# A change to a kernel

A Trainium2 kernel in Tile for eight cores. Each change is traced through the code before it is run; then its result is given, and at the end why.

## The inputs

From the reference program:

~~~python
kernel_name = 'mk_conv_preact_d2_conv_nhwc768_r4_8c146f'
_drawn_inputs = setup_float32
def setup_float32(seed: int=0):
    np.random.seed(seed)
    _w = jnp.asarray
    def _rec_inputs():
        import jax
        import jax.numpy as jnp
        _gk = jax.random.key(0)
        x = -0.0001538 + 1 * jax.random.normal(jax.random.fold_in(_gk, 1), (8, 32, 32, 192), jnp.float32)
        return x
    x = _rec_inputs()
    def _L0_conv_setup():
        import jax, jax.numpy as jnp
        import numpy as np
        DIM = 192
        NUM_HEADS = 12
        key = jax.random.key(0)
        k1, k2, k3 = jax.random.split(key, 3)
        x = jax.random.normal(k1, (8, 32, 32, DIM), dtype=jnp.float32)
        lim_qkv = float(np.sqrt(6.0 / (DIM + 3 * DIM)))
        lim_o = float(np.sqrt(6.0 / (DIM + DIM)))
        w_qkv = jax.random.uniform(k2, (DIM, 3 * DIM), jnp.float32, -lim_qkv, lim_qkv)
        w_o = jax.random.uniform(k3, (DIM, DIM), jnp.float32, -lim_o, lim_o)
        return {'x': x, 'w_qkv': w_qkv, 'w_o': w_o}
    _L0_conv_all = _L0_conv_setup()
    _L0_conv_in = {k: v for k, v in _L0_conv_all.items() if k in ('w_qkv', 'w_o')}
    del _L0_conv_all
    def _L1_conv_setup():
        import jax, jax.numpy as jnp
        import numpy as np
        DIM = 192
        NUM_BLOCKS = 4
        BLOCK = DIM // NUM_BLOCKS
        SCALE = 0.02
        def _block_mul(t, w):
            return jnp.einsum('...bd,bdk->...bk', t, w)
        key = jax.random.key(0)
        ks = jax.random.split(key, 7)
        x = jax.random.normal(ks[0], (8, 16, 16, DIM), dtype=jnp.float32)
        w1 = SCALE * jax.random.normal(ks[1], (2, NUM_BLOCKS, BLOCK, BLOCK), dtype=jnp.float32)
        b1 = SCALE * jax.random.normal(ks[2], (2, NUM_BLOCKS, BLOCK), dtype=jnp.float32)
        w2 = SCALE * jax.random.normal(ks[3], (2, NUM_BLOCKS, BLOCK, BLOCK), dtype=jnp.float32)
        b2 = SCALE * jax.random.normal(ks[4], (2, NUM_BLOCKS, BLOCK), dtype=jnp.float32)
        lim = 1.0 / np.sqrt(DIM)
        bias_w = jax.random.uniform(ks[5], (DIM, DIM), minval=-lim, maxval=lim, dtype=jnp.float32)
        bias_b = jax.random.uniform(ks[6], (DIM,), minval=-lim, maxval=lim, dtype=jnp.float32)
        return {'x': x, 'w1': w1, 'b1': b1, 'w2': w2, 'b2': b2, 'bias_w': bias_w, 'bias_b': bias_b}
    _L1_conv_all = _L1_conv_setup()
    _L1_conv_in = {k: v for k, v in _L1_conv_all.items() if k in ('w1', 'b1', 'w2', 'b2', 'bias_w', 'bias_b')}
    del _L1_conv_all
    return {'x': x, 'L0_conv_w_qkv': _L0_conv_in['w_qkv'], 'L0_conv_w_o': _L0_conv_in['w_o'], 'L1_conv_w1': _L1_conv_in['w1'], 'L1_conv_b1': _L1_conv_in['b1'], 'L1_conv_w2': _L1_conv_in['w2'], 'L1_conv_b2': _L1_conv_in['b2'], 'L1_conv_bias_w': _L1_conv_in['bias_w'], 'L1_conv_bias_b': _L1_conv_in['bias_b']}
def setup_float32(seed=0):
    import zlib
    import numpy as np
    out = dict(_drawn_inputs(seed))
    spreads = {}
    factors = {'L1_conv_w1': 3.392, 'L1_conv_b1': 8.0, 'L1_conv_w2': 2.739}
    for name, (base, spread) in spreads.items():
        noise = np.random.default_rng([zlib.crc32(name.encode()), seed]).standard_normal(out[name].shape)
        drawn = base * np.exp(spread * noise) if base else spread * noise
        out[name] = jnp.asarray(drawn.astype(out[name].dtype))
    for name, factor in factors.items():
        out[name] = (out[name] * factor).astype(out[name].dtype)
    return out
def setup_inputs():
    return {k: jnp.asarray(v).astype(jnp.bfloat16) for k, v in setup_float32(0).items()}
~~~

## The kernel

This version passes the check below.

~~~python
from collections import deque
import contextlib
import ml_dtypes
import numpy as np
import concourse.bass as bass
import concourse.tile as tile
from concourse import mybir
from concourse.libnrt import PhysicalAddress, get_dma_mask_from_physical, logical_to_physical_core_id
BF = mybir.dt.bfloat16
F32 = mybir.dt.float32
U32 = mybir.dt.uint32
ACT = mybir.ActivationFunctionType
ALU = mybir.AluOpType
RG = [list(range(8))]
PIECES = [(0, 2), (2, 3), (3, 4)]
def input_shard_spec():
    return {"x": (("core_a", "core_b", "hbm"), None, None, None)}
def _consts():
    p = np.arange(128)[:, None]
    a = np.arange(4)[None, :]
    tok = p * 4 + a
    h, w = tok // 32, tok % 32
    ke = np.arange(272)
    kh = np.concatenate([2 * (ke // 17), 2 * (ke // 17) + 1])
    kw = np.concatenate([ke % 17, ke % 17])
    th = 2 * np.pi * ((h[:, :, None] * kh + w[:, :, None] * kw) % 32) / 32.0
    fwd = np.concatenate([np.cos(th), -np.sin(th)], axis=2) / 32.0
    c = np.where((kw == 0) | (kw == 16), 1.0, 2.0) / 32.0
    thi = th.transpose(2, 1, 0).reshape(544, 512)
    ire = c[:, None] * np.cos(thi)
    iim = -c[:, None] * np.sin(thi)
    inv = np.zeros((128, 9, 512))
    for par in range(2):
        o = 272 * par
        for j in range(2):
            inv[:, 4 * par + j] = ire[o + j * 128:o + (j + 1) * 128]
            inv[:, 4 * par + 2 + j] = iim[o + j * 128:o + (j + 1) * 128]
        inv[64 * par:64 * par + 16, 8] = ire[o + 256:o + 272]
        inv[64 * par + 32:64 * par + 48, 8] = iim[o + 256:o + 272]
    bf = ml_dtypes.bfloat16
    ident = np.eye(128).astype(bf)
    g = np.kron(np.eye(16), np.ones((6, 6)) / 6144.0).astype(np.float32)
    return fwd.astype(bf), inv.astype(bf), ident, g
def kernel(tc, ins, outs):
    nc = tc.nc
    x = ins["x"]
    out = outs[0]
    fwd_np, inv_np, id_np, g_np = _consts()
    fwd_d = nc.inline_tensor(fwd_np, name="c_fwd")
    inv_d = nc.inline_tensor(inv_np, name="c_inv")
    id_d = nc.inline_tensor(id_np, name="c_id")
    g_d = nc.inline_tensor(g_np, name="c_g")
    V, S, P, T = nc.vector, nc.scalar, nc.gpsimd, nc.tensor
    W, NCH = 256, 4
    with contextlib.ExitStack() as es:
        es.enter_context(tc.manual_schedule(engines={mybir.EngineType.PE}))
        cst = es.enter_context(tc.sbuf_pool(name="cst", bufs=1))
        ppool = es.enter_context(tc.sbuf_pool(name="pp", bufs=8))
        wk = es.enter_context(tc.sbuf_pool(name="wk", bufs=2))
        xs = cst.tile([128, 8, 192], BF, name="xs")
        xsv = xs[:].rearrange("p (a s) c -> p s a c", s=2)
        xv = x[:, :, :, :].flatten().rearrange("(s p a c) -> s p a c", s=2, p=128, a=4)
        nc.sync.dma_start(out=xsv[:, 0], in_=xv[0])
        nc.scalar.dma_start(out=xsv[:, 1], in_=xv[1])
        ident = cst.tile([128, 128], BF, name="ident")
        nc.sync.dma_start(out=ident[:], in_=id_d[:, :])
        wqkv = cst.tile([96, 2, 576], BF, name="wqkv")
        nc.scalar.dma_start(out=wqkv[:], in_=ins["L0_conv_w_qkv"][:, :].rearrange("(a p) n -> p a n", p=96))
        gm = cst.tile([96, 96], F32, name="gm")
        nc.sync.dma_start(out=gm[:], in_=g_d[:, :])
        wo = cst.tile([96, 2, 192], BF, name="wo")
        nc.sync.dma_start(out=wo[:], in_=ins["L0_conv_w_o"][:, :].rearrange("(a p) n -> p a n", p=96))
        bw = cst.tile([96, 2, 192], BF, name="bw")
        nc.sync.dma_start(out=bw[:], in_=ins["L1_conv_bias_w"][:, :].rearrange("(a p) n -> p a n", p=96))
        w1bd = cst.tile([96, 2, 3, 96], BF, name="w1bd")
        w2bd = cst.tile([96, 2, 2, 96], BF, name="w2bd")
        wqp = cst.tile([96, 2, 12, 32], BF, name="wqp")
        wkp = cst.tile([96, 2, 12, 32], BF, name="wkp")
        V.memset(wkp[:].bitcast(U32), 0)
        V.memset(wqp[:].bitcast(U32), 0)
        ones = cst.tile([128, 1], BF, name="ones")
        V.memset(ones[:], 1.0)
        warm = cst.tile([128, 512], BF, name="warm")
        P.memset(warm[:].bitcast(U32), 0)
        P.memset(w1bd[:].bitcast(U32), 0)
        P.memset(w2bd[:].bitcast(U32), 0)
        for hf in range(2):
            for b in range(2):
                sl = slice(48 * b, 48 * b + 48)
                nc.sync.dma_start(out=w1bd[sl, hf, 0:2, sl], in_=ins["L1_conv_w1"][:, 2 * hf + b, :, :].rearrange("r d k -> d r k"))
                nc.sync.dma_start(out=w2bd[sl, hf, :, sl], in_=ins["L1_conv_w2"][:, 2 * hf + b, :, :].rearrange("r d k -> d r k"))
        b1 = cst.tile([96, 2, 2], BF, name="b1")
        b2c = cst.tile([96, 2, 2], BF, name="b2c")
        for hf in range(2):
            nc.sync.dma_start(out=b1[:, :, hf:hf + 1], in_=ins["L1_conv_b1"][:, 2 * hf:2 * hf + 2, :].rearrange("r b k -> (b k) r").unsqueeze(2))
            nc.sync.dma_start(out=b2c[:, :, hf:hf + 1], in_=ins["L1_conv_b2"][:, 2 * hf:2 * hf + 2, :].rearrange("r b k -> (b k) r").unsqueeze(2))
        brow = cst.tile([97, 2, 2, 96], BF, name="brow")
        nc.sync.dma_start(out=brow[96:97, :, :, :], in_=ins["L1_conv_b2"][:, :, :].rearrange("r (h b) k -> h r (b k)", h=2).unsqueeze(0))
        bbrow = cst.tile([97, 192], BF, name="bbrow")
        nc.sync.dma_start(out=bbrow[96:97, :], in_=ins["L1_conv_bias_b"][:].unsqueeze(0))
        fwd = cst.tile([128, 4, 1088], BF, name="fwd")
        inv = cst.tile([128, 9, 512], BF, name="inv")
        for t in range(0, 4, 2):
            nc.sync.dma_start(out=fwd[:, t:t + 2, :], in_=fwd_d[:, t:t + 2, :])
        nc.sync.dma_start(out=inv[:], in_=inv_d[:, :, :])
        for hf in range(2):
            P.tensor_copy(wkp[:, hf, :, 0:16], wqkv[:, hf, 192:384].rearrange("p (h d) -> p h d", h=12))
        for hf in range(2):
            P.tensor_copy(wqp[:, hf, :, 0:16], wqkv[:, hf, 0:192].rearrange("p (h d) -> p h d", h=12))
        vaug = cst.tile([128, 8, 12, 17], BF, name="vaug")
        V.memset(vaug[:, :, :, 16:17], 1.0)
        mhalf = cst.tile([96, 2], F32, name="mhalf")
        P.memset(mhalf[:], -0.5)
        xT = cst.tile([96, 2, 1024], BF, name="xT")
        xn = cst.tile([96, 2, 1024], BF, name="xn")
        qT = cst.tile([128, 3, 1024], BF, name="qT")
        kT = cst.tile([128, 3, 1024], BF, name="kT")
        x1 = cst.tile([128, 8, 192], BF, name="x1")
        x1T = cst.tile([97, 2, 1024], BF, name="x1T")
        P.memset(x1T[96:97, :, :].bitcast(U32), 0x3F803F80)
        r1 = cst.tile([97, 2, 560], BF, name="r1")
        i1 = cst.tile([96, 2, 560], BF, name="i1")
        P.memset(r1[0:96, :, 544:560], 0.0)
        P.memset(r1[96:97, :, :].bitcast(U32), 0x3F803F80)
        P.memset(i1[:, :, 544:560], 0.0)
        sums = cst.tile([96, 2, 2, NCH], F32, name="sums")
        def rstd_from(gs, name):
            var = wk.tile([96, 2, 1], F32, name=f"var{name}", bufs=1)
            V.tensor_tensor(var[:], gs[:, :, 0:1], gs[:, :, 0:1], ALU.mult)
            V.tensor_tensor(var[:], gs[:, :, 1:2], var[:], ALU.subtract)
            V.tensor_scalar(var[:], var[:], 0.0, 1e-5, ALU.max, ALU.add)
            rs = wk.tile([96, 2], F32, name=f"rs{name}", bufs=1)
            P.tensor_tensor(rs[:], var[:].rearrange("p a b -> p (a b)"), mhalf[:], ALU.pow)
            return rs
        def qk_proj(dst, wp, g, c0, c1, ps, eng):
            n = c1 - c0
            for hf in range(2):
                T.matmul(ps[:, 0:n], wp[:, hf, 4 * g:4 * g + 4, :].rearrange("p h d -> p (h d)"), xn[:, hf, c0:c1], start=hf == 0, stop=hf == 1)
            if eng == 0:
                V.tensor_copy(dst[:, g, c0:c1], ps[:, 0:n])
            else:
                S.copy(dst[:, g, c0:c1], ps[:, 0:n])
        with tc.psum_pool(name="ps0", bufs=1) as ps0:
            wm = ps0.tile([128, 512], F32, name="wm")
            for _ in range(7):
                T.matmul(wm[:], warm[:, 0:128], warm[:], start=True, stop=True)
            xTp = [ps0.tile([96, 1024], BF, name=f"xTp{hf}") for hf in range(2)]
            xsq = wk.tile([128, 8, 192], BF, name="xsq", bufs=1)
            sv = xsq[:].rearrange("p (a s) c -> p s a c", s=2)
            V.tensor_tensor(sv[:, 0], xsv[:, 0], xsv[:, 0], ALU.mult)
            V.tensor_tensor(sv[:, 1], xsv[:, 1], xsv[:, 1], ALU.mult)
            stp = ps0.tile([96, 2, 2], F32, name="stp")
            us = [0, 2, 4, 6, 1, 3, 5, 7]
            for i, u in enumerate(us):
                for hf in range(2):
                    T.transpose(xTp[hf][:, u * 128:(u + 1) * 128], xs[:, u, hf * 96:(hf + 1) * 96], ident[:])
            for i, u in enumerate(us):
                for hf in range(2):
                    cs = slice(hf * 96, (hf + 1) * 96)
                    T.matmul(stp[:, hf, 0:1], xs[:, u, cs], ones[:], start=i == 0 and hf == 0, stop=False, skip_group_check=True)
                    T.matmul(stp[:, hf, 1:2], xsq[:, u, cs], ones[:], start=False, stop=i == 7 and hf == 1, skip_group_check=True)
            st1 = wk.tile([96, 2, 2], F32, name="st1", bufs=1)
            V.tensor_copy(st1[:], stp[:])
            gp = ps0.tile([96, 2, 2], F32, name="gp")
            T.matmul(gp[:].rearrange("p a b -> p (a b)"), gm[:], st1[:].rearrange("p a b -> p (a b)"), start=True, stop=True)
            gs1 = wk.tile([96, 2, 2], F32, name="gs1", bufs=1)
            V.tensor_copy(gs1[:], gp[:])
            rs1 = rstd_from(gs1, "1")
            for c in range(2):
                for hf in range(2):
                    sl = slice(c * 512, (c + 1) * 512)
                    S.copy(xT[:, hf, sl], xTp[hf][:, sl])
            for c in range(2):
                for hf in range(2):
                    sl = slice(c * 512, (c + 1) * 512)
                    V.tensor_scalar(xn[:, hf, sl], xT[:, hf, sl], gs1[:, hf, 0:1], rs1[:, hf:hf + 1], ALU.subtract, ALU.mult)
            for _ in range(5):
                T.matmul(wm[:], warm[:, 0:128], warm[:], start=True, stop=True)
            qk_proj(kT, wkp, 0, 0, 512, ps0.tile([128, 512], F32, name="k0a"), 0)
            qk_proj(qT, wqp, 0, 0, 256, ps0.tile([128, 512], F32, name="q0a"), 1)
            qk_proj(kT, wkp, 0, 512, 1024, ps0.tile([128, 512], F32, name="k0b"), 0)
        part = cst.tile([96, 2, 4, 272], F32, name="part")
        pbf = cst.tile([96, 2, 4, 272], BF, name="pbf")
        xf = cst.tile([96, 2, 4, 272], BF, name="xf")
        w2cr = cst.tile([97, 2, 192], BF, name="w2cr")
        w2ci = cst.tile([96, 2, 192], BF, name="w2ci")
        bwT = cst.tile([96, 2, 192], BF, name="bwT")
        b1f = cst.tile([96, 2, 2], F32, name="b1f")
        psA = es.enter_context(tc.psum_pool(name="psA", bufs=1, reuse_waits="tile"))
        psM = es.enter_context(tc.psum_pool(name="psM", bufs=1, reuse_waits="tile"))
        def mbank(k):
            pool, tag = ((psM, "m"), (psA, "av"))[k]
            return pool.tile([128, 512], F32, name="mb", tag=tag)
        def v_proj(tp, k):
            ps = mbank(k)[:, 0:384].rearrange("p (t n) -> p t n", t=2)
            for i in range(2):
                t = 2 * tp + i
                for hf in range(2):
                    T.matmul(ps[:, i, :], xn[:, hf, t * 128:(t + 1) * 128], wqkv[:, hf, 384:576], start=hf == 0, stop=hf == 1)
            V.tensor_copy(vaug[:, 2 * tp:2 * tp + 2, :, 0:16], ps.rearrange("p t (h d) -> p t h d", h=12))
        def setup_w2(hf):
            def run():
                tp = psM.tile([96, 2, 96], BF, name="w2t", tag="m")
                for r in range(2):
                    T.transpose(tp[:, r, :], w2bd[:, hf, r, :], ident[0:96, 0:96])
                w2t = wk.tile([96, 2, 96], BF, name="w2ts", bufs=2)
                V.tensor_copy(w2t[:], tp[:])
                setup_state[hf] = w2t
            def run2():
                w2t = setup_state[hf]
                pp = psM.tile([97, 3, 96], F32, name="w2p", tag="m")
                T.matmul(pp[0:96, 0, :], w2t[:, 0, :], w2bd[:, hf, 1, :], start=True, stop=True)
                T.matmul(pp[0:96, 1, :], w2t[:, 1, :], w2bd[:, hf, 1, :], start=True, stop=True)
                T.matmul(pp[96:97, 2, :], b2c[:, 0, hf:hf + 1], w2bd[:, hf, 1, :], start=True, stop=True)
                V.tensor_copy(w2cr[0:96, hf, 0:96], w2bd[:, hf, 0, :])
                V.tensor_copy(w2cr[0:96, hf, 96:192], pp[0:96, 0, :])
                V.tensor_scalar(w2ci[:, hf, 0:96], w2bd[:, hf, 1, :], -1.0, None, ALU.mult)
                V.tensor_tensor(w2ci[:, hf, 96:192], w2bd[:, hf, 0, :], pp[0:96, 1, :], ALU.subtract)
                V.tensor_copy(w2cr[96:97, hf, 0:96], brow[96:97, hf, 0, :])
                V.tensor_tensor(w2cr[96:97, hf, 96:192], pp[96:97, 2, :], brow[96:97, hf, 1, :], ALU.add)
            return [run, run2]
        setup_state = {}
        def setup_misc():
            V.tensor_scalar(w1bd[:, :, 2, :], w1bd[:, :, 1, :], -1.0, None, ALU.mult)
            V.tensor_copy(b1f[:], b1[:])
            bp = psM.tile([96, 2, 192], BF, name="bwt", tag="m")
            for ci in range(2):
                for oi in range(2):
                    T.transpose(bp[:, ci, oi * 96:(oi + 1) * 96], bw[:, oi, ci * 96:(ci + 1) * 96], ident[0:96, 0:96])
            V.tensor_copy(bwT[:], bp[:])
        banks = [(c, g, kp, j) for c in range(NCH) for g in range(3) for kp in range(4) for j in range(4)]
        tiles = [banks[i:i + 3] for i in range(0, len(banks), 3)]
        NT = len(tiles)
        ptiles = []
        avp = {}
        fills = deque()
        def post_norm(c):
            av = avp[c][:, 0:408].rearrange("p (q h d) -> p q h d", q=2, h=12)
            rc = wk.tile([128, 2, 12, 1], F32, name="rc")
            V.reciprocal(rc[:], av[:, :, :, 16:17])
            at = wk.tile([128, 2, 192], BF, name="at")
            V.tensor_tensor(at[:].rearrange("p q (h d) -> p q h d", h=12), av[:, :, :, 0:16], rc[:].broadcast_to([128, 2, 12, 16]), ALU.mult)
            return at
        def post_tr(c, at):
            atp = psM.tile([96, 2, W], BF, name="atp", tag="m")
            for hf in range(2):
                for q in range(2):
                    T.transpose(atp[:, hf, q * 128:(q + 1) * 128], at[:, q, hf * 96:(hf + 1) * 96], ident[:])
            aT = wk.tile([96, 2, W], BF, name="aT")
            V.tensor_copy(aT[:], atp[:])
            return aT
        def post_x1(c, aT, k=0):
            xp = mbank(k)[:, 0:384].rearrange("p (q n) -> p q n", q=2)
            for q in range(2):
                for hf in range(2):
                    T.matmul(xp[:, q, :], aT[:, hf, q * 128:(q + 1) * 128], wo[:, hf, :], start=hf == 0, stop=hf == 1)
            V.tensor_tensor(x1[:, 2 * c:2 * c + 2, :], xp, xs[:, 2 * c:2 * c + 2, :], ALU.add)
            xeo = wk.tile([128, 2, 192], BF, name="xeo")
            V.tensor_tensor(xeo[:, 0, :], x1[:, 2 * c, :], x1[:, 2 * c + 1, :], ALU.add)
            V.tensor_tensor(xeo[:, 1, :], x1[:, 2 * c, :], x1[:, 2 * c + 1, :], ALU.subtract)
            return xeo
        def post_x1T(c, aT, k=0):
            xtp = mbank(k)[0:96, :].rearrange("p (o w) -> p o w", o=2)
            for oh in range(2):
                for hf in range(2):
                    T.matmul(xtp[:, oh, :], wo[:, hf, oh * 96:(oh + 1) * 96], aT[:, hf, :], start=hf == 0, stop=hf == 1)
            cs = slice(c * W, (c + 1) * W)
            for oh in range(2):
                V.scalar_tensor_tensor(x1T[0:96, oh, cs], xtp[:, oh, :], 0.0, xT[:, oh, cs], ALU.add, ALU.add, accum_out=sums[:, oh, 0, c:c + 1])
            for oh in range(2):
                sq = wk.tile([96, W], BF, name="sqs")
                if c == NCH - 1:
                    S.activation(sq[:], x1T[0:96, oh, cs], ACT.Square, accum_out=sums[:, oh, 1, c:c + 1])
                else:
                    V.scalar_tensor_tensor(sq[:], x1T[0:96, oh, cs], 0.0, x1T[0:96, oh, cs], ALU.add, ALU.mult, accum_out=sums[:, oh, 1, c:c + 1])
        def post_dft(c, xeo, hf, f):
            dp = psM.tile([96, 272], F32, name="dp", tag="m")
            T.matmul(dp[:], xeo[:, f % 2, hf * 96:(hf + 1) * 96], fwd[:, c, f * 272:(f + 1) * 272], start=True, stop=True)
            if c == 0:
                V.tensor_copy(part[:, hf, f, :], dp[:])
            else:
                dst = pbf if c == NCH - 2 else part
                V.tensor_tensor(dst[:, hf, f, :], dp[:], part[:, hf, f, :], ALU.add)
        def queue_post(c, at):
            st = {}
            fills.append(lambda: st.update(aT=post_tr(c, at)))
            fills.append(lambda: st.update(xeo=post_x1(c, st["aT"])))
            fills.append(lambda: post_x1T(c, st["aT"]))
            for hf in range(2):
                for f in range(4):
                    fills.append(lambda hf=hf, f=f: post_dft(c, st["xeo"], hf, f))
        with tc.psum_pool(name="psS", bufs=2, reuse_waits="tile") as psS:
            def emit_scores(i):
                ps = psS.tile([128, 3, 512], F32, name="sps", tag="s")
                for k in range(2):
                    for b, (c, g, kp, j) in enumerate(tiles[i]):
                        r = slice(32 * j, 32 * j + 16)
                        kt = 2 * kp + k
                        T.matmul(ps[:, b, k * W:(k + 1) * W], kT[r, g, kt * 128:(kt + 1) * 128], qT[r, g, c * W:(c + 1) * W], start=True, stop=True, tile_position=(32 * j, 0))
                pt = ppool.tile([128, 3, 2, W], BF, name="pt", tag="pt")
                S.activation(pt[:].rearrange("p a k w -> p (a k w)"), ps[:].rearrange("p a w -> p (a w)"), ACT.Exp, scale=0.25)
                ptiles.append(pt)
            def emit_av(i):
                pt = ptiles[i]
                for b, (c, g, kp, j) in enumerate(tiles[i]):
                    first = (g, kp, j) == (0, 0, 0)
                    if first:
                        avp[c] = mbank(1)
                    av = avp[c][:, 0:408].rearrange("p (q h d) -> p q h d", q=2, h=12)
                    h = 4 * g + j
                    for k in range(2):
                        kt = 2 * kp + k
                        for q in range(2):
                            T.matmul(av[:, q, h, :], pt[:, b, k, q * 128:(q + 1) * 128], vaug[:, kt, h, :],
                                     start=first and k == 0 and q == 0, stop=(g, kp, j) == (2, 3, 3) and k == 1 and q == 1, skip_group_check=True)
                    if (g, kp, j) == (2, 3, 3):
                        at = post_norm(c)
                        if c < NCH - 1:
                            queue_post(c, at)
                        else:
                            last["at"] = at
            last = {}
            early = {
                0: [lambda: v_proj(0, 0), lambda: v_proj(1, 1)],
                1: [lambda: v_proj(2, 0), lambda: v_proj(3, 1)],
                2: [lambda: qk_proj(kT, wkp, 1, 0, 512, mbank(0), 0), lambda: qk_proj(kT, wkp, 1, 512, 1024, mbank(1), 0)],
                3: [lambda: qk_proj(qT, wqp, 1, 0, 512, mbank(0), 0)],
            }
            for (d, w, g, c0) in [(kT, wkp, 2, 0), (kT, wkp, 2, 512), (qT, wqp, 2, 0), (qT, wqp, 0, 256), (qT, wqp, 0, 512), (qT, wqp, 1, 512), (qT, wqp, 2, 512)]:
                c1 = 512 if c0 < 512 else 1024
                fills.append(lambda d=d, w=w, g=g, c0=c0, c1=c1: qk_proj(d, w, g, c0, c1, mbank(0), 0))
            fills.append(setup_misc)
            for hf in range(2):
                fills.extend(setup_w2(hf))
            nav = 0
            for i in range(NT):
                emit_scores(i)
                for fn in early.get(i, []):
                    fn()
                if i >= 4:
                    n = 0
                    while nav <= i - 2 and n < 2:
                        emit_av(nav)
                        nav += 1
                        n += 1
                    if fills:
                        fills.popleft()()
            while fills:
                fills.popleft()()
            while nav < NT:
                emit_av(nav)
                nav += 1
        pid = nc.sync.partition_id()
        rcv, ys = [], []
        for (a0, a1) in PIECES:
            ys.append(cst.tile([128, 2, a1 - a0, 192], BF, name=f"y{a0}"))
            rcv.append(cst.tile([128, 7, 2, a1 - a0, 192], BF, name=f"rcv{a0}"))
            P.memset(rcv[-1][:].bitcast(U32), 0)
        psT = es.enter_context(tc.psum_pool(name="psT", bufs=6, reuse_waits="tile"))
        def tbank():
            return psT.tile([128, 512], F32, name="tb", tag="t")
        c = NCH - 1
        dps = {}
        pieces = [(hf, f) for f in (0, 2, 1, 3) for hf in range(2)]
        for (hf, f) in pieces[:6]:
            dps[hf, f] = tbank()
            T.matmul(dps[hf, f][0:96, 0:272], ident[0:96, 0:96], pbf[:, hf, f, :], start=True, stop=False)
        aT = post_tr(c, last["at"])
        xeo = post_x1(c, aT, 1)
        post_x1T(c, aT, 0)
        w1s = cst.tile([96, 2, 3, 96], BF, name="w1s")
        bwTs = cst.tile([97, 2, 192], BF, name="bwTs")
        n_ev = [0]
        def dft_last(hf, f):
            T.matmul(dps[hf, f][0:96, 0:272], xeo[:, f % 2, hf * 96:(hf + 1) * 96], fwd[:, c, f * 272:(f + 1) * 272], start=False, stop=True)
            lo = 1 if f == 0 else 0
            (S.copy if n_ev[0] % 2 else V.tensor_copy)(xf[:, hf, f, lo:], dps[hf, f][0:96, lo:272])
            if f == 0:
                V.tensor_copy(dc[:, hf, :], dps[hf, f][0:96, 0:1])
            n_ev[0] += 1
        dc = wk.tile([96, 2, 1], F32, name="dc", bufs=1)
        for (hf, f) in pieces[:6]:
            dft_last(hf, f)
        for (hf, f) in pieces[6:]:
            dps[hf, f] = tbank()
            T.matmul(dps[hf, f][0:96, 0:272], ident[0:96, 0:96], pbf[:, hf, f, :], start=True, stop=False)
            dft_last(hf, f)
        gp2 = mbank(1)[0:96, 0:16]
        T.matmul(gp2, gm[:], sums[:].rearrange("p a b c -> p (a b c)"), start=True, stop=True)
        gs2 = wk.tile([96, 2, 2], F32, name="gs2", bufs=1)
        V.tensor_reduce(gs2[:].rearrange("p a b -> p (a b)"), gp2.rearrange("p (ab c) -> p ab c", c=NCH), mybir.AxisListType.X, ALU.add)
        rs2 = rstd_from(gs2, "2")
        for hf in range(2):
            V.tensor_scalar(w1s[:, hf, :, :], w1bd[:, hf, :, :], rs2[:, hf:hf + 1], None, ALU.mult)
        V.scalar_tensor_tensor(xf[:, :, 0, 0:1], gs2[:, :, 0:1], -32.0, dc[:], ALU.mult, ALU.add)
        mneg = wk.tile([96, 2], BF, name="mneg", bufs=1)
        V.tensor_scalar(mneg[:], gs2[:, :, 0:1].rearrange("p a b -> p (a b)"), -1.0, None, ALU.mult)
        for hf in range(2):
            V.tensor_scalar(bwTs[0:96, hf, :], bwT[:, hf, :], rs2[:, hf:hf + 1], None, ALU.mult)
        def mlp1(par, hf):
            fs = slice(272 * par, 272 * par + 272)
            rp = tbank()[0:96, 0:272]
            T.matmul(rp, w1s[:, hf, 0, :], xf[:, hf, par, :], start=True, stop=False)
            T.matmul(rp, w1s[:, hf, 2, :], xf[:, hf, 2 + par, :], start=False, stop=True)
            S.activation(r1[0:96, hf, fs], rp, ACT.Relu, bias=b1f[:, 0, hf:hf + 1])
            ip = tbank()[0:96, 0:272]
            T.matmul(ip, w1s[:, hf, 1, :], xf[:, hf, par, :], start=True, stop=False)
            T.matmul(ip, w1s[:, hf, 0, :], xf[:, hf, 2 + par, :], start=False, stop=True)
            V.tensor_scalar(i1[:, hf, fs], ip, b1f[:, 1, hf:hf + 1], 0.0, ALU.add, ALU.max)
        Y = cst.tile([128, 9, 192], BF, name="Y")
        def mlp2(par, j):
            fs = slice(272 * par + j * 128, 272 * par + (j + 1) * 128)
            yp = tbank()[:, 0:384].rearrange("p (h n) -> p h n", h=2)
            for hf in range(2):
                T.matmul(yp[:, hf, :], r1[:, hf, fs], w2cr[:, hf, :], start=True, stop=False)
                T.matmul(yp[:, hf, :], i1[:, hf, fs], w2ci[:, hf, :], start=False, stop=True)
            ypv = yp.rearrange("p h (r c) -> p h r c", r=2)
            S.copy(Y[:, 4 * par + j, :].rearrange("p (h c) -> p h c", h=2), ypv[:, :, 0, :])
            V.tensor_copy(Y[:, 4 * par + 2 + j, :].rearrange("p (h c) -> p h c", h=2), ypv[:, :, 1, :])
        def mlp2_rest():
            yp = tbank()[:, 0:192].rearrange("p (h c) -> p h c", h=2)
            for par in range(2):
                fs = slice(272 * par + 256, 272 * par + 288)
                for ri in range(2):
                    q = 64 * par + 32 * ri
                    for hf in range(2):
                        T.matmul(yp[q:q + 32, hf, :], r1[:, hf, fs], w2cr[:, hf, 96 * ri:96 * ri + 96], start=True, stop=False, tile_position=(0, q))
                        T.matmul(yp[q:q + 32, hf, :], i1[:, hf, fs], w2ci[:, hf, 96 * ri:96 * ri + 96], start=False, stop=True, tile_position=(0, q))
            S.copy(Y[:, 8, :].rearrange("p (h c) -> p h c", h=2), yp)
        bx = cst.tile([128, 4, 2, 192], F32, name="bx")
        def bias_tile(a):
            bp = tbank()[:, 0:384].rearrange("p (s n) -> p s n", s=2)
            for s in range(2):
                ts = slice((2 * a + s) * 128, (2 * a + s + 1) * 128)
                T.matmul(bp[:, s, :], x1T[0:96, 0, ts], bwTs[0:96, 0, :], start=True, stop=False)
                T.matmul(bp[:, s, :], x1T[0:97, 1, ts], bwTs[0:97, 1, :], start=False, stop=True)
            V.tensor_tensor(bx[:, a, :, :], bp, x1[:, 2 * a:2 * a + 2, :], ALU.add)
        mlp1(0, 0)
        mlp1(0, 1)
        rowp = mbank(0)
        for hf in range(2):
            T.matmul(rowp[96:97, 0:192], mneg[:, hf:hf + 1], bwTs[0:96, hf, :], start=hf == 0, stop=hf == 1)
        V.tensor_tensor(bwTs[96:97, 1, :], rowp[96:97, 0:192], bbrow[96:97, :], ALU.add)
        mlp1(1, 0)
        mlp1(1, 1)
        mlp2(0, 0)
        mlp2(0, 1)
        bias_tile(0)
        mlp2(1, 0)
        mlp2(1, 1)
        mlp2_rest()
        def inv_tile(a):
            pi, (a0, a1) = next((i, pc) for i, pc in enumerate(PIECES) if pc[0] <= a < pc[1])
            ts = slice(a * 128, (a + 1) * 128)
            ep, op = tbank()[:, 0:192], tbank()[:, 0:192]
            for par, ps in ((0, ep), (1, op)):
                for j in range(4):
                    T.matmul(ps, inv[:, 4 * par + j, ts], Y[:, 4 * par + j, :], start=j == 0, stop=False)
                q = slice(64 * par, 64 * par + 64)
                T.matmul(ps, inv[q, 8, ts], Y[q, 8, :], start=False, stop=True, tile_position=(64 * par, 0))
            esb = wk.tile([128, 192], F32, name="esb")
            S.copy(esb[:], ep)
            sd = wk.tile([128, 2, 192], F32, name="sd")
            V.tensor_tensor(sd[:, 0, :], op, esb[:], ALU.add)
            V.tensor_tensor(sd[:, 1, :], esb[:], op, ALU.subtract)
            V.tensor_tensor(ys[pi][:, :, a - a0, :], sd[:], bx[:, a, :, :], ALU.add)
        for a in range(4):
            inv_tile(a)
            if a < 3:
                bias_tile(a + 1)
        ov = out[:, :, :, :].flatten().rearrange("(r s p a c) -> p r s a c", r=8, s=2, p=128, a=4)
        NP = len(PIECES)
        with tc.collective(replica_groups=RG, shared_outs=[r[:] for r in rcv], sems=NP) as cc:
            for arm in tc.SwitchCoreId([mybir.EngineType.Pool]):
                rank = arm.logical % 8
                base = arm.logical - rank
                p0 = logical_to_physical_core_id(base, arm.node_id_4)
                if rank:
                    pa = PhysicalAddress.from_phys(p0, node_id=arm.node_id_4)
                    mask = get_dma_mask_from_physical(int(arm) % 128, p0)
                    for i in range(NP):
                        cc.remote_dma(rcv[i][:, rank - 1].rearrange("p s a c -> p (s a c)"), ys[i][:].rearrange("p s a c -> p (s a c)"),
                                      remote_sem=cc.sems[i], pid=pa.pnc, routing_id=pa.rid, dma_engine_mask=mask)
                else:
                    cc.wait_entry_barrier(synchronizes=[r[:] for r in rcv])
                    tot = sum(bin(get_dma_mask_from_physical(logical_to_physical_core_id(base + r, arm.node_id_4), p0)).count("1") for r in range(1, 8))
                    for i in range(NP):
                        cc.wait_inc(cc.sems[i], tot, acquire=[rcv[i][:]])
            for i, (a0, a1) in enumerate(PIECES):
                for s in range(2):
                    nc.sync.dma_start(out=ov[:, 0, s, a0:a1, :], in_=ys[i][:, s], cond=pid == 0)
            for i, (a0, a1) in enumerate(PIECES):
                for s in range(2):
                    nc.sync.dma_start(out=ov[:, 1:8, s, a0:a1, :], in_=rcv[i][:, :, s], cond=pid == 0)
~~~

## The check

Each version is built for the chip and then run in the instruction-level simulator with its race detector on. The run must end, and the outputs must be finite and agree with the reference within bounds. A version can fail by a data race, a semaphore race, a deadlock, NaN or inf, wrong values, a read of memory that it has not written, or a refusal by the build. The simulator fills memory that was never written with NaN and refuses most reads of bytes that still belong to an earlier tile. Tile gives a tile its slot at its first write; tiles of one tag take their slots in the order in which the code first writes them, while other ready work may be reordered; a deadlock over slots is found when the kernel is built.

## Change 1, to the kernel above

~~~diff
--- before.py
+++ after.py
@@ -107,7 +107,8 @@
             P.tensor_copy(wkp[:, hf, :, 0:16], wqkv[:, hf, 192:384].rearrange("p (h d) -> p h d", h=12))
         for hf in range(2):
             P.tensor_copy(wqp[:, hf, :, 0:16], wqkv[:, hf, 0:192].rearrange("p (h d) -> p h d", h=12))
-        vaug = cst.tile([128, 8, 12, 17], BF, name="vaug")
+        vaug = cst.tile([128, 8, 12, 32], BF, name="vaug")
+        V.memset(vaug[:, :, :, 16:32].bitcast(U32), 0)
         V.memset(vaug[:, :, :, 16:17], 1.0)
         mhalf = cst.tile([96, 2], F32, name="mhalf")
         P.memset(mhalf[:], -0.5)
@@ -232,14 +233,21 @@
         tiles = [banks[i:i + 3] for i in range(0, len(banks), 3)]
         NT = len(tiles)
         ptiles = []
-        avp = {}
+        avp, ots, otp = {}, {}, {}
         fills = deque()
+        def post_otr(c, g, k=0):
+            if g == 0:
+                otp[c] = (psM, "m")[0].tile([128, 2, 3, 128], BF, name="otp", tag="m")
+            for q in range(2):
+                T.transpose(otp[c][:, q, g, :], ots[c, g][:, q * 128:(q + 1) * 128], ident[:])
         def post_norm(c):
-            av = avp[c][:, 0:408].rearrange("p (q h d) -> p q h d", q=2, h=12)
+            for g in range(3):
+                post_otr(c, g)
+            ov_ = otp[c][:].rearrange("p q g (j d) -> p q (g j) d", d=32)
             rc = wk.tile([128, 2, 12, 1], F32, name="rc")
-            V.reciprocal(rc[:], av[:, :, :, 16:17])
+            V.reciprocal(rc[:], ov_[:, :, :, 16:17])
             at = wk.tile([128, 2, 192], BF, name="at")
-            V.tensor_tensor(at[:].rearrange("p q (h d) -> p q h d", h=12), av[:, :, :, 0:16], rc[:].broadcast_to([128, 2, 12, 16]), ALU.mult)
+            V.tensor_tensor(at[:].rearrange("p q (h d) -> p q h d", h=12), ov_[:, :, :, 0:16], rc[:].broadcast_to([128, 2, 12, 16]), ALU.mult)
             return at
         def post_tr(c, at):
             atp = psM.tile([96, 2, W], BF, name="atp", tag="m")
@@ -281,9 +289,10 @@
             else:
                 dst = pbf if c == NCH - 2 else part
                 V.tensor_tensor(dst[:, hf, f, :], dp[:], part[:, hf, f, :], ALU.add)
-        def queue_post(c, at):
+        def queue_post(c):
             st = {}
-            fills.append(lambda: st.update(aT=post_tr(c, at)))
+            fills.append(lambda: st.update(at=post_norm(c)))
+            fills.append(lambda: st.update(aT=post_tr(c, st["at"])))
             fills.append(lambda: st.update(xeo=post_x1(c, st["aT"])))
             fills.append(lambda: post_x1T(c, st["aT"]))
             for hf in range(2):
@@ -302,24 +311,24 @@
                 ptiles.append(pt)
             def emit_av(i):
                 pt = ptiles[i]
+                groups = []
                 for b, (c, g, kp, j) in enumerate(tiles[i]):
-                    first = (g, kp, j) == (0, 0, 0)
-                    if first:
-                        avp[c] = mbank(1)
-                    av = avp[c][:, 0:408].rearrange("p (q h d) -> p q h d", q=2, h=12)
-                    h = 4 * g + j
+                    if not groups or groups[-1][0] != (c, g):
+                        groups.append(((c, g), []))
+                    groups[-1][1].append((b, kp, j))
+                for (c, g), units in groups:
+                    if units[0][1:] == (0, 0):
+                        avp[c, g] = mbank(1)
                     for k in range(2):
-                        kt = 2 * kp + k
-                        for q in range(2):
-                            T.matmul(av[:, q, h, :], pt[:, b, k, q * 128:(q + 1) * 128], vaug[:, kt, h, :],
-                                     start=first and k == 0 and q == 0, stop=(g, kp, j) == (2, 3, 3) and k == 1 and q == 1, skip_group_check=True)
-                    if (g, kp, j) == (2, 3, 3):
-                        at = post_norm(c)
-                        if c < NCH - 1:
-                            queue_post(c, at)
-                        else:
-                            last["at"] = at
-            last = {}
+                        for b, kp, j in units:
+                            kt = 2 * kp + k
+                            T.matmul(avp[c, g][32 * j:32 * j + 32, 0:W], vaug[:, kt, 4 * g + j, :], pt[:, b, k, :],
+                                     start=kt == 0, stop=kt == 7, tile_position=(0, 32 * j))
+                    if units[-1][1:] == (3, 3):
+                        ots[c, g] = wk.tile([128, W], BF, name="ot", bufs=6)
+                        V.tensor_copy(ots[c, g][:], avp[c, g][:, 0:W])
+                        if g == 2 and c < NCH - 1:
+                            queue_post(c)
             early = {
                 0: [lambda: v_proj(0, 0), lambda: v_proj(1, 1)],
                 1: [lambda: v_proj(2, 0), lambda: v_proj(3, 1)],
@@ -365,7 +374,7 @@
         for (hf, f) in pieces[:6]:
             dps[hf, f] = tbank()
             T.matmul(dps[hf, f][0:96, 0:272], ident[0:96, 0:96], pbf[:, hf, f, :], start=True, stop=False)
-        aT = post_tr(c, last["at"])
+        aT = post_tr(c, post_norm(c))
         xeo = post_x1(c, aT, 1)
         post_x1T(c, aT, 0)
         w1s = cst.tile([96, 2, 3, 96], BF, name="w1s")
~~~

### Trace

1. The diff, hunk by hunk.
   - `vaug` goes from 17 to 32 columns per head, with a zero memset of 16:32 as U32 before the memset of column 16 to 1.0.
   - `ots` and `otp` are new dicts; `post_otr` puts bf16 transposes into a psM tag "m" tile; `post_norm` reads that tile instead of `avp[c]`.
   - `queue_post` loses `at` and gains one fill per chunk.
   - `emit_av` groups units by (c, g), takes `mbank(1)` per (c, g), swaps stationary and moving operands, writes 32-partition strips, and copies the bank to `ot` (wk, 6 buffers).
   - The tail calls `post_norm(c)` before `post_tr`.

2. `vaug` bytes. Columns 0:16 come from `v_proj`, `vaug[:, 2 * tp:2 * tp + 2, :, 0:16]`, for tp 0..3, so kt 0..7. Columns 16:32 come from the zero memset, and column 16 then from 1.0. Both memsets are on Vector and overlap; Tile tracks the WAW pair, so the ones land last. The U32 view of 16:32 starts at byte 32 of a 64-byte row, covers 32 bytes, and every outer step is a multiple of 4 bytes, so it is aligned and whole. The other U32 bitcasts keep the last dimension whole, while this one is a slice with a gap after it; nothing printed shows the bitcast needing more than an even innermost run. That leaves a small residue.

3. The new matmul: stationary `vaug[:, kt, 4 * g + j, :]` is [128, 32], moving `pt[:, b, k, :]` is [128, 256], output `avp[c, g][32 * j:32 * j + 32, 0:W]` is [32, 256] fp32, 1024 bytes in one bank. Contraction is over the 128 keys of kt, which is the partition axis of both: `pt` partitions came from `kT[..., kt*128:...]` as score columns, `vaug` partitions from tokens of tile kt. The tile position (0, 32j) matches the output's start partition; `mlp2_rest` prints positions up to (0, 96) with 32-column operands as well. Legal.

4. Do the four strips' accumulation groups damage one another? For one (c, g), `start=kt == 0` fires once per j, while other strips' groups are open in the same bank. The Trainium skill's PSUM page gives the zero region on trn2 as the bank times the quadrants the matmul writes, and states that groups in different quadrants of one bank are independent. Strip j is exactly quadrant j, so a start in j=1 leaves j=0's bits set. Column tiles may also share a bank. The call drops `skip_group_check=True`; a check that follows the zero region sees four separate regions, each with one start and one stop. No printed line shows a coarser check.

5. Unit order by hand. Tile 0 holds (0,0,0,j) for j=0,1,2: k=0 gives kt=0 for the three strips with start, k=1 gives kt=1. Tile 1 holds j=3 of kp=0, then kp=1 j=0,1: with k=0, strip 3 gets kt=0 (start) and strips 0, 1 get kt=2; with k=1, strip 3 gets kt=1 and strips 0, 1 get kt=3. No strip sees kt=0 after another of its own kt. A (c, g) has 16 banks, so tile 5 holds banks 15, 16, 17: (0,0,3,3), then (0,1,0,0) and (0,1,0,1). `groups` splits it into two. The first ends with `units[-1][1:] == (3, 3)` and is copied; the second begins with `units[0][1:] == (0, 0)` and takes a new bank. Tile 63 ends at (3,2,3,3). Each strip gets eight matmuls; all 128 partitions of columns 0:256 are written before `V.tensor_copy(ots[c, g][:], avp[c, g][:, 0:W])`.

6. Tag "av", one slot. The second group of tile 5 waits for Vector to read the first bank. That copy depends on earlier PE matmuls and a free `ot` slot only. The early `mbank(1)` users run at i=0..2, ahead of `emit_av` at i>=4. In the tail, `post_x1(c, aT, 1)` and `gp2` come after the last copy. No cycle there.

7. Can `ot` run out? Six slots hold two chunks; chunk c+2's g=0 copy needs `post_norm(c)` already issued on PE. Fills start with 7+1+4=12 entries, popped from i=4 to i=15. `nav` catches up: i=4 emits tiles 0, 1; i=5 emits 2, 3; from i=6 one per trip, tile i-2. Tile 15, the end of c=0, runs at i=17, and the queue is empty then, so `post_norm(0)` pops on that same trip. The chunk now queues 1+1+1+1+8=12 fills, ending at i=28. Chunk 1 ends at tile 31, i=33; chunk 2 at tile 47, i=49, done by i=60. Chunk 2's first copy, at the end of bank 111 (tile 37, i=39), is far after i=17. Chunk 3's `ot` tiles reuse chunk 1's slots, freed by the transposes of i=33. Closed.

8. Tag "m", one slot. `post_norm` writes `otp` with six transposes, then Vector reads it twice. The next "m" tile, `atp`, follows in the next fill and needs `at`, which needs only those reads. In the tail `post_norm(3)` comes first, then `atp`. The six preceding `tbank` matmuls read `pbf`, written at c=2. No reversed order.

9. Transposes. `otp` is [128, 2, 3, 128] bf16, 1536 bytes, within one bank. Input `ots[c, g][:, q*128:...]` is [128, 128] bf16 and output is bf16 of unit step and even length starting on 4-byte boundaries, the form in which each element lands at its own address. Partition 32j+d becomes column 32j+d, so `p q g (j d) -> p q (g j) d` yields head 4g+j, matching `4 * g + j`. Column 16 is the sum of exponentials. The Vector reads take one PSUM input each, at bf16 alignment.

10. Precision. Numerators and denominators are now rounded to bf16 before the division, about 2^-9 each; `at` was bf16 already, and accumulation is still fp32 in PSUM. The effect reaches x1 through `wo` and a residual. It should stay small beside existing bf16 rounding.

11. Names. `last["at"]` is gone from both its writer and its reader, and no `last` lookup remains. `avp` is keyed (c, g) everywhere. `queue_post(c)` binds its own c and `st["at"]` is set one fill before its use. SBUF grows by 2880 bytes for `vaug` and 3072 for `ot`, small against the big tiles printed.

12. Weighing. No fault was followed to a failure. The riskiest new access is the concurrent groups in one bank, closed by `tile_position=(0, 32 * j)` with each output on its own quadrant. Residual doubts are the sliced bitcast, a stricter group check, and the extra rounding. The forecast is a pass.

Verdict before the run: it passes the check (chance of passing: 83 in 100).

### Result

The version passed the check.

## Why change 1 passed

A near version deadlocked:

~~~text
concourse.bass_interp.DeadlockException: Deadlock detected!
Tile mb_445 (needed by I-447, InstMatmult from kernel.py::324) is waiting for a slot of tag 'av' of pool 'psA' (bufs=1); all of that tag's slots are held by mb_375.
If the tiles on a line above must be live at the same time, raise bufs= for their tag or give some of them another tag.
Core 0, ins I-448, InstMatmult from kernel.py::324 deadlocked waiting for instruction I-447, InstMatmult from kernel.py::324 to start in instruction I-448
Core 0, ins I-449, InstMatmult from kernel.py::324 deadlocked waiting for instruction I-448, InstMatmult from kernel.py::324 to start in instruction I-449
[cut]
~~~

From that version to this one:

~~~diff
--- before.py
+++ after.py
@@ -312,18 +312,18 @@
             def emit_av(i):
                 pt = ptiles[i]
+                groups = []
                 for b, (c, g, kp, j) in enumerate(tiles[i]):
-                    if (kp, j) == (0, 0):
+                    if not groups or groups[-1][0] != (c, g):
+                        groups.append(((c, g), []))
+                    groups[-1][1].append((b, kp, j))
+                for (c, g), units in groups:
+                    if units[0][1:] == (0, 0):
                         avp[c, g] = mbank(1)
-                    if (kp, j) == (3, 3):
-                        done = (c, g)
-                    else:
-                        done = None
-                for k in range(2):
-                    for b, (c, g, kp, j) in enumerate(tiles[i]):
-                        kt = 2 * kp + k
-                        T.matmul(avp[c, g][32 * j:32 * j + 32, 0:W], vaug[:, kt, 4 * g + j, :], pt[:, b, k, :],
-                                 start=kt == 0, stop=kt == 7, tile_position=(0, 32 * j))
-                for b, (c, g, kp, j) in enumerate(tiles[i]):
-                    if (kp, j) == (3, 3):
+                    for k in range(2):
+                        for b, kp, j in units:
+                            kt = 2 * kp + k
+                            T.matmul(avp[c, g][32 * j:32 * j + 32, 0:W], vaug[:, kt, 4 * g + j, :], pt[:, b, k, :],
+                                     start=kt == 0, stop=kt == 7, tile_position=(0, 32 * j))
+                    if units[-1][1:] == (3, 3):
                         ots[c, g] = wk.tile([128, W], BF, name="ot", bufs=6)
                         V.tensor_copy(ots[c, g][:], avp[c, g][:, 0:W])
~~~

The weakest place is a tile that holds units of two (c, g) pairs while tag "av" of psA has one slot. A pair has 16 units and a tile has 3, so tile 5 holds (0,0,3,3), (0,1,0,0) and (0,1,0,1).

The passing code walks `for (c, g), units in groups:` outside `for k in range(2):`. Both matmuls of (0,0,3,3) and `V.tensor_copy(ots[c, g][:], avp[c, g][:, 0:W])` are therefore written before the first matmul into the new bank. The slot can be released.

The near version had `for k in range(2):` outside. At tile 5 it wrote k=0 of (0,0,3,3), then k=0 of (0,1,0,0), the first write of the new bank. The old bank still lacked its k=1 matmul, and its copy came later still. PE is under `tc.manual_schedule(engines={mybir.EngineType.PE})`, so the message's I-448 waits behind I-447. Tile mb_445 waits on mb_375. Tile 5 is the first tile that straddles two pairs, so PE stops there first, and these are its new and old banks.

The deciding rule comes from the check's text (a slot is taken at first write) and the message (bufs=1, held slot). The four strips sharing a bank rest on the Trainium skill's PSUM page: groups in different quadrants of one bank are independent. A simulator pass does not prove this for the chip; a chip run is not run.

The trace in hindsight. The forecast was right. Steps 5 and 6 decided it: step 5 found that tile 5 splits "into two" groups, and step 6 that the copy depends on "earlier PE matmuls and a free `ot` slot only". Step 6 did not name the loop order that makes this so, nor the PE schedule line.

Recounted: 192 units make 64 tiles; chunk 0 ends at tile 15, emitted at i=17; 12 fills per chunk; bank 111 lies in tile 37; `vaug` grows by 2880 bytes and `ot` takes 3072.

The result settles, for the check, the doubts of steps 2, 4 and 10: the sliced bitcast, the group check, and the rounding for these inputs. Step 4's remark on the unseen check and step 10's size of error were guesses.

To carry over. When a matmul loop is regrouped, with PE under `tc.manual_schedule`, over tiles that can straddle two accumulators sharing a one-slot PSUM tag, check that the old accumulator's last matmul is written before the new accumulator's first write.
